# A change to a kernel

A Trainium2 kernel in raw Bass for eight cores. Each change is traced through the code before it is run; then its result is given, and at the end why.

## The inputs

From the reference program:

~~~python
kernel_name = 'mk_sandwich_d1_jaxref_4096_eb784c'
def setup_inputs(seed: int = 0):
    np.random.seed(seed)
    _w = jnp.asarray
    def _L0_attn_setup():
        import jax, jax.numpy as jnp
        import numpy as np
        NUM_Q_HEADS = 32
        NUM_KV_HEADS = 8
        GROUP = NUM_Q_HEADS // NUM_KV_HEADS
        HEAD_DIM = 128
        ROPE_BASE = 10000.0
        def _rope_cos_sin(seq_len, head_dim, dtype):
            inv_freq = 1.0 / ROPE_BASE ** (jnp.arange(0, head_dim, 2, dtype=jnp.float32) / head_dim)
            ang = jnp.arange(seq_len, dtype=jnp.float32)[:, None] * inv_freq[None, :]
            return (jnp.cos(ang).astype(dtype), jnp.sin(ang).astype(dtype))
        def _apply_rope(x, cos, sin):
            x1, x2 = jnp.split(x, 2, axis=-1)
            c = cos[None, :, None, :]
            s = sin[None, :, None, :]
            return jnp.concatenate([x1 * c - x2 * s, x2 * c + x1 * s], axis=-1)
        key = jax.random.key(seed)
        k1, k2, k3 = jax.random.split(key, 3)
        B, S, E = (2, 2048, 4096)
        x = jax.random.normal(k1, (B, S, E), dtype=jnp.float32)
        w_in = jax.random.normal(k2, (6144, E), dtype=jnp.float32) * 0.02
        w_out = jax.random.normal(k3, (E, E), dtype=jnp.float32) * 0.02
        return {'x': x, 'w_in': w_in, 'w_out': w_out}
    _L0_attn_in = _L0_attn_setup()
    def _L0_ffn_setup():
        import jax, jax.numpy as jnp
        import numpy as np
        @jax.custom_vjp
        def ste_sign(w):
            return jnp.sign(w)
        def _ste_fwd(w):
            return (jnp.sign(w), w)
        def _ste_bwd(w, g):
            mask = ((w > -1) & (w < 1)).astype(g.dtype)
            return (g * mask,)
        ste_sign.defvjp(_ste_fwd, _ste_bwd)
        key = jax.random.key(seed)
        k = jax.random.split(key, 6)
        B, S, H, O, E = (4, 2048, 4096, 4096, 8)
        return {'x': jax.random.normal(k[0], (B, S, H), dtype=jnp.float32), 'weight': jax.random.normal(k[1], (O, H), dtype=jnp.float32) * 0.02, 'bias': jax.random.normal(k[2], (O,), dtype=jnp.float32) * 0.02, 'gate_w': jax.random.normal(k[3], (E, H), dtype=jnp.float32) * 0.02, 'in_channel_scale': jax.random.normal(k[4], (E, H), dtype=jnp.float32), 'out_channel_scale': jax.random.normal(k[5], (E, O), dtype=jnp.float32)}
    _L0_ffn_in = _L0_ffn_setup()
    _d = {
        "L0_attn_x": _L0_attn_in["x"],
        "L0_attn_w_in": _L0_attn_in["w_in"],
        "L0_attn_w_out": _L0_attn_in["w_out"],
        "L0_ffn_weight": _L0_ffn_in["weight"],
        "L0_ffn_bias": _L0_ffn_in["bias"],
        "L0_ffn_gate_w": _L0_ffn_in["gate_w"],
        "L0_ffn_in_channel_scale": _L0_ffn_in["in_channel_scale"],
        "L0_ffn_out_channel_scale": _L0_ffn_in["out_channel_scale"],
    }
    _x0 = _d["L0_attn_x"]
    _d["L0_attn_x"] = jax.random.normal(jax.random.fold_in(jax.random.key(seed), 1), (8, 2048, 4096), dtype=_x0.dtype)
    del _x0
    return _d
~~~

## The kernel

This version passes the check below. Parts that the changes do not touch are left out, as marked.

~~~python
import numpy as np
import ml_dtypes
import concourse.bass as bass
import concourse.mybir as mybir
from concourse.bass_utils import run_bass_kernel_spmd
F32 = mybir.dt.float32
BF16 = mybir.dt.bfloat16
FP8 = mybir.dt.float8e4
AF = mybir.ActivationFunctionType
ALU = mybir.AluOpType
AX = mybir.AxisListType
BF16NP = ml_dtypes.bfloat16
E = 4096
S = 2048
D = 128
NQH = 32
NKVH = 8
EPS = 1e-5
ROPE_BASE = 10000.0
ALPHA = float(1.0 / np.sqrt(np.float64(D)))
MARGIN = 72.0
def f_mm(out, lhsT, rhs, start=True, stop=True):
    return lambda e: e.matmul(out, lhsT, rhs, start=start, stop=stop)
def f_tr(out, in_, ident):
    return lambda e: e.transpose(out, in_, ident)
def f_act(out, in_, func, bias=0.0, scale=1.0):
    return lambda e: e.activation(out, in_, func, bias=bias, scale=scale)
def f_sign8(out, in_):
    return lambda e: e.activation(out, in_, AF.Sign, saturate=False)
def f_acc(out, in_, func, bias, scale, accum):
    return lambda e: e.activation(out, in_, func, bias=bias, scale=scale, accum_out=accum)
def f_acopy(out, in_):
    return lambda e: e.copy(out, in_)
def f_tt(out, a, b, op):
    return lambda e: e.tensor_tensor(out, a, b, op=op)
def f_ts(out, a, s1, s2, op0, op1):
    return lambda e: e.tensor_scalar(out, a, s1, s2, op0=op0, op1=op1)
def f_stt(out, a, s, b, op0, op1):
    return lambda e: e.scalar_tensor_tensor(out, a, s, b, op0, op1)
def f_vcopy(out, in_):
    return lambda e: e.tensor_copy(out, in_)
def f_max(out, in_, negate=False):
    return lambda e: e.reduce_max(out, in_, axis=AX.X, negate=negate)
def f_rcp(out, in_):
    return lambda e: e.reciprocal(out, in_)
def f_bst(out, in_):
    return lambda e: e.bn_stats(out, in_)
def f_bag(out, in_):
    return lambda e: e.bn_aggr(out, in_)
def f_set(out, v):
    return lambda e: e.memset(out, v)
def f_dma(out, in_):
    return lambda e: e.dma_start(out=out, in_=in_)
class Prog:
    ENGS = ("sync", "scalar", "vector", "tensor", "gpsimd")
    OWN = {"scalar": "sA", "vector": "sV", "tensor": "sT", "gpsimd": "sP"}
    def __init__(self, nc):
        self.nc = nc
        self.q = {k: [] for k in self.ENGS}
        self.sem = {}
        self.met = {k: {} for k in self.ENGS}
    def count(self, name):
        if name not in self.sem:
            self.sem[name] = [self.nc.alloc_semaphore(name), 0]
        return self.sem[name]
    def put(self, eng, make, waits, name, n):
        pairs = []
        for tok in waits:
            if tok is None:
                continue
            nm, v = tok
# ... lines 72 to 74 left out
            pairs.append((self.sem[nm][0], v))
        tgt = None
        tok = None
        if name is not None:
            s = self.count(name)
            s[1] += n
            tgt = (s[0], n)
            tok = (name, s[1])
        def f(e, make=make, tgt=tgt, pairs=tuple(pairs)):
            for (h, v) in pairs:
                e.wait_ge(h, v)
            i = make(e)
            if tgt is not None:
                i.then_inc(*tgt)
        self.q[eng].append(f)
        return tok
    def pe(self, make, waits=(), sig=False):
        return self.put("tensor", make, waits, "sT" if sig else None, 1)
    def act(self, make, waits=()):
        return self.put("scalar", make, waits, "sA", 1)
    def dve(self, make, waits=()):
        return self.put("vector", make, waits, "sV", 1)
    def load(self, eng, out, in_, name, waits=()):
        return self.put(eng, f_dma(out, in_), waits, name, 16)
    def now(self, *names):
        return [(n, self.sem[n][1]) for n in names if n in self.sem and self.sem[n][1] > 0]
    def wait(self, eng, toks):
        pairs = tuple((self.sem[t[0]][0], t[1]) for t in toks)
        self.q[eng].append(lambda e, pairs=pairs: [e.wait_ge(h, v) for (h, v) in pairs])
class Bank:
    def __init__(self, t):
        self.f = t[:, :]
        self.h = t[:, :].bitcast(BF16)
        self.free = []
class Side:
    def __init__(self, name, gen, a, b, total):
        self.name, self.gen, self.a, self.b, self.total = name, gen, a, b, total
        self.done = 0.0
        self.over = False
    def advance(self, idx):
        if self.over or idx < self.a:
            return
        late = idx >= self.b
        goal = self.total * (idx - self.a) / (self.b - self.a)
        while late or self.done < goal:
            w = next(self.gen, None)
            if w is None:
                self.over = True
                return
            self.done += w
def latest(*lists):
    best = {}
    for toks in lists:
        for tok in toks:
            if tok is not None and best.get(tok[0], 0) < tok[1]:
                best[tok[0]] = tok[1]
    return list(best.items())
def build_program():
    nc = bass.Bass("TRN2", target_bir_lowering=False)
    dt_in = lambda n, s, t: nc.dram_tensor(n, s, t, kind="ExternalInput").ap()
    scr = lambda n, s, t: nc.dram_tensor(n, s, t, kind="Internal").ap()
    xin = dt_in("xin", [S, E], F32)
    wqk = dt_in("wqk", [40, 128, 4096], F32)
    wv = dt_in("wv", [2, 4, 128, 4096], F32)
    wout = dt_in("wout", [8, 4, 128, 4096], F32)
    wffn = dt_in("wffn", [8, 4, 128, 4096], F32)
    gate_in = dt_in("gate_in", [128, 256], F32)
    ics_in = dt_in("ics_in", [128, 1024], F32)
    ocs_in = dt_in("ocs_in", [128, 1024], F32)
    bias_in = dt_in("bias_in", [1, E], F32)
    ident_in = dt_in("ident_in", [128, 128], BF16)
    tri_in = dt_in("tri_in", [128, 128], BF16)
    cos_in = dt_in("cos_in", [128, S], BF16)
    sin_in = dt_in("sin_in", [128, S], BF16)
    out = nc.dram_tensor("out", [S, E], F32, kind="ExternalOutput").ap()
    Qs = scr("Qs", [4, 32, 128, 512], BF16)
    As = scr("As", [4, 128, 32 * 512], BF16)
    out2s = scr("out2s", [S, E], BF16)
    x2s = scr("x2s", [S, E], F32)
    ys = scr("ys", [1024, E], BF16)
    wfs = scr("wfs", [8, 4, 128, 4096], FP8)
    K = 1024
    BASE = 16512
    R0, R1, R2 = BASE, BASE + 32 * K, BASE + 64 * K
    VN = 129
    VBYTES = 8 * 8 * VN * 2
    K0 = BASE + 96 * K
    V0 = K0 + 16 * K
    K1 = V0 + VBYTES
    V1 = K1 + 16 * K
    W0 = V1 + VBYTES
    F0 = W0 + 32 * K
    al = nc.alloc_sbuf_tensor_at
    blk = {n: al(f"blk_{n}", [128, 16384], BF16, offset=o) for n, o in
           (("r0", R0), ("r1", R1), ("r2", R2), ("kv0", K0), ("kv1", K1))}
    k_sb = [al(f"k_sb{i}", [128, 8 * 1024], BF16, offset=o) for i, o in enumerate((K0, K1))]
    v_sb = [al(f"v_sb{i}", [128, 64 * VN], BF16, offset=o) for i, o in enumerate((V0, V1))]
    wsl = [al(f"wsl{i}", [128, 4096], BF16, offset=o) for i, o in enumerate(
        [W0 + i * 8 * K for i in range(4)] + [R2 + 16 * K, R2 + 24 * K])]
    wsg = [al(f"wsg{i}", [128, 4096], FP8, offset=W0 + i * 4 * K) for i in range(8)]
    sgw = [al(f"sgw{i}", [128, 4096], BF16, offset=K1 + i * 12 * K) for i in range(2)]
    sgo = [al(f"sgo{i}", [128, 4096], FP8, offset=K1 + i * 12 * K + 8 * K) for i in range(2)]
    x1 = [al(f"x1_{i}", [128, E], F32, offset=o) for i, o in enumerate((K1, R2, K0))]
    xl1 = [al(f"xl1_{i}", [128, E], BF16, offset=V1 + i * 8 * K) for i in range(2)]
    qb = [al(f"qb{i}", [128, 512], BF16, offset=R1 + i * K) for i in range(4)]
    pt = [al(f"pt{i}", [128, 512], BF16, offset=R1 + (4 + i) * K) for i in range(10)]
    an = [al(f"an{i}", [128, 512], BF16, offset=R1 + (14 + i) * K) for i in range(2)]
    rec = [al(f"rec{i}", [128, 4], F32, offset=R1 + (16 + i) * K) for i in range(2)]
    ast = [al(f"ast{i}", [128, 512], BF16, offset=R1 + (24 + i) * K) for i in range(3)]
    o2a = [al(f"o2a{i}", [128, 512], BF16, offset=R1 + (27 + i) * K) for i in range(4)]
    x5 = al("x5", [128, E], F32, offset=R1)
    o5 = al("o5", [128, E], BF16, offset=R1 + 16 * K)
    ics = al("ics", [128, 1024], BF16, offset=R1 + 24 * K)
    ocs = al("ocs", [128, 1024], BF16, offset=R1 + 26 * K)
    rt = [al(f"rt{i}", [128, 1024], BF16, offset=R1 + (28 + 2 * i) * K) for i in range(2)]
    xfc = [al(f"xfc{i}", [128, 1024], F32, offset=R1 + i * 6 * K) for i in range(4)]
    yfc = [al(f"yfc{i}", [128, 1024], BF16, offset=R1 + i * 6 * K + 4 * K) for i in range(4)]
    xtc = [al(f"xtc{i}", [128, 1024], F32, offset=R1 + i * 4 * K) for i in range(6)]
    xtd = [al(f"xtd{i}", [128, 1024], F32, offset=R2 + i * 4 * K) for i in range(8)]
    yk = al("yk", [128, 8 * 4096], BF16, offset=K0)
    o = F0
    def small(n, shape, t, nbytes):
        nonlocal o
        r = al(n, shape, t, offset=o)
        o += nbytes
        return r
    ident = small("ident", [128, 128], BF16, 256)
    ones = small("ones", [128, 128], BF16, 256)
    tri = small("tri", [128, 128], BF16, 256)
    rsb = small("rsb", [128, 128], BF16, 256)
    bn = small("bn", [128, 96], F32, 384)
    mv = small("mv", [128, 96], F32, 384)
    epsc = small("epsc", [128, 8], F32, 32)
    rsm = small("rsm", [128, 32], F32, 128)
    qmx = small("qmx", [128, 128], F32, 512)
# ... lines 210 to 221 left out
    yt = small("yt", [128, 512], F32, 2 * K)
    osb = [small(f"osb{i}", [128, 512], BF16, K) for i in range(4)]
    bia = small("bia", [128, 512], F32, 2 * K)
    yst = [small(f"yst{i}", [128, 512], BF16, K) for i in range(3)]
    o = p_end + 2048
    o2b = [small(f"o2b{i}", [128, 512], BF16, K) for i in range(8)]
    psum = [nc.alloc_psum_tensor(f"ps{i}", [128, 512], F32) for i in range(8)]
    bank = [Bank(t) for t in psum]
    MB, RB, VB = bank[0:4], bank[4:6], bank[6:8]
    p = Prog(nc)
    pe, act, dve, load = p.pe, p.act, p.dve, p.load
    turn = {"m": 0, "s": 0, "s4": 0}
    def next_m():
        turn["m"] += 1
        return MB[(turn["m"] - 1) % len(MB)]
    def next_s():
        turn["s"] += 1
        return RB[(turn["s"] - 1) % 2]
    def next_s4():
        turn["s4"] += 1
        return bank[4 + (turn["s4"] - 1) % 4]
    tc = [load("sync", d[:, :], s[:, :], f"c{i}") for i, (d, s) in enumerate(
        ((ident, ident_in), (tri, tri_in)))]
    c_eps = dve(f_set(epsc[:, 0:1], EPS))
# ... lines 246 to 248 left out
    def load_tables(tb, free):
        s = tb % 2
        a = load("sync", cosb[s][:, :], cos_in[:, tb * 512:(tb + 1) * 512], f"cos{s}", free)
        b = load("sync", sinb[s][:, :], sin_in[:, tb * 512:(tb + 1) * 512], f"sin{s}", free)
        tabs[tb] = [a, b]
    def rstd_of(c, tok):
        a = act(f_act(mv[:, c + 2:c + 3], mv[:, c + 1:c + 2], AF.Ln, bias=epsc[:, 0:1]), [tok, c_eps])
        return act(f_act(mv[:, c + 3:c + 4], mv[:, c + 2:c + 3], AF.Exp, scale=-0.5), [a])
    def shift_of(c, toks):
        return dve(f_ts(mv[:, c + 4:c + 5], mv[:, c:c + 1], mv[:, c + 3:c + 4], -1.0,
                        ALU.mult, ALU.mult), toks)
    XB = {0: "r0", 1: "r1", 2: "r2", 3: "r0"}
    xt_ready = {0: [], 1: [], 2: [], 3: []}
# ... lines 262 to 267 left out
    def ln1_load(t):
        xi = t % 3 if t < 8 else 0
        loaded[t] = [load("sync", x1[xi][:, c * 1024:(c + 1) * 1024],
                          xin[t * 128:(t + 1) * 128, c * 1024:(c + 1) * 1024],
                          f"x{xi}{c}", x1_free[xi]) for c in range(4)]
# ... lines 273 to 284 left out
        toks = []
# ... lines 286 to 293 left out
        tb, j = t // 4, t % 4
        xl = xl1[t % 2]
        dst = blk[XB[tb]].ap().rearrange("p (a b) -> p a b", b=512)
        tk = None
# ... lines 298 to 314 left out
    groups = []
# ... lines 316 to 322 left out
    F_FIRST = groups.index(("f", 0, (0, 1)))
    def w_source(g, s):
        kind, i, _ = groups[g]
        if kind == "q":
            return wqk[i * 4 + s]
        if kind == "k":
            return wqk[32 + i * 4 + s]
        return {"v": wv, "o": wout}[kind][i, s]
    def slot(g, c):
        return [[0, 1, 2, 3], [4, 5, 0, 1]][g][c] if g < 2 else (c + 2) % 4
    def chunk(g, c):
        if g < F_FIRST:
            return wsl[slot(g, c)]
        return wsg[(g - F_FIRST) % 2 * 4 + c]
    w_tok = {}
    calls = {}
    step = [0]
    def at(idx, f):
        calls.setdefault(idx, []).append(f)
    def w_load(g, c, free):
        if g < F_FIRST:
            w_tok[g, c] = load("gpsimd", chunk(g, c)[:, :], w_source(g, c), f"w{slot(g, c)}", free)
        else:
            i = groups[g][1]
            w_tok[g, c] = load("gpsimd", chunk(g, c)[:, :], wfs[i, c], f"ws{(g - F_FIRST) % 2 * 4 + c}",
                               free + [sg_tok[i, c]])
# ... lines 349 to 367 left out
        def fetch(n):
            if n < 32:
                got[n] = load("gpsimd", sgw[n % 2][:, :], wffn[n // 4, n % 4], f"sgw{n % 2}", w_free[n % 2])
# ... lines 371 to 395 left out
    norm_tok = {}
    def rope(b, tok, kind, h, tb):
        s = tb % 2
        n = nrope["u"] % 3
        nrope["u"] += 1
        a = dve(f_tt(t1[:, :], b.f, cosb[s][:, :], ALU.mult), [tok] + tabs[tb] + t_free[0])
        dve(f_tt(t2[0:64, :], b.f[64:128, :], sinb[s][64:128, :], ALU.mult))
        c = dve(f_tt(t2[64:128, :], b.f[0:64, :], sinb[s][0:64, :], ALU.mult))
        b.free = [c]
        if kind == "q":
            qs = nrope["q"] % 2
            nrope["q"] += 1
            dst = qst[qs][:, :]
            d = dve(f_tt(dst, t1[:, :], t2[:, :], ALU.add), [a, c] + qst_free[qs])
            col = qmx[:, tb * 32 + h:tb * 32 + h + 1]
        else:
            off = h * 1024 + (tb % 2) * 512
            dst = k_sb[tb // 2][:, off:off + 512]
            d = dve(f_tt(dst, t1[:, :], t2[:, :], ALU.add), [a, c] + kv_over[tb // 2])
            k_ready[tb // 2] = [d]
            col = kmx[:, tb * 8 + h:tb * 8 + h + 1]
        t_free[0] = [d]
        due = []
        def square():
            if not due:
                due.append(act(f_act(qsq[n][:, :], dst, AF.Square), [d] + qsq_free[n]))
                if kind == "q":
                    q_tok[tb, h] = load("sync", Qs[tb, h], dst, f"qs{qs}", [d])
                    qst_free[qs] = [q_tok[tb, h], due[0]]
        at(step[0] + 5, square)
        def norm():
            square()
            nbk = next_m()
            tk = pe(f_mm(nbk.f, ones[:, :], qsq[n][:, :]), [due[0], c_one] + nbk.free, sig=True)
            qsq_free[n] = [tk]
            nbk.free = [dve(f_max(col, nbk.f), [tk])]
            norm_tok[tb] = nbk.free
        norm_due.append(norm)
    def flush_norms(keep=0):
        while len(norm_due) > keep:
            norm_due.pop(0)()
    xuse = {}
    def pass_qk(g, kind, i, tb, last):
        x = blk[XB[tb]]
        for s in range(4):
            b = next_m()
            tk = None
            for ec in range(32):
                w = ()
                if ec == 0:
                    w = b.free + [w_tok[g, s]] + xt_ready[tb]
                tk = pe(f_mm(b.f, chunk(g, s)[:, ec * 128:(ec + 1) * 128], x[:, ec * 512:(ec + 1) * 512],
                             ec == 0, ec == 31), w, sig=(ec == 31))
                if ec == 19:
                    flush_norms(1)
                if ec == 31:
                    xuse["x", tb] = [tk]
                if ec % 4 == 3:
                    yield 1
            if last:
                w_next(g, s, [tk])
            rope(b, tk, kind, i * 4 + s, tb)
    a_tok = {}
    def pass_c(g, kind, i, tb, last, c_inner, before=None):
        x = blk[{"v": XB, "o": AB, "f": FB}[kind][tb]]
        flush_norms()
        bs = [next_m() for _ in range(4)]
        order = [(c, j) for c in range(4) for j in range(4)]
        if c_inner:
            order = [(c, j) for j in range(4) for c in range(4)]
        for c, j in order:
            b = bs[j]
            if c == 0 and before:
                before(tb * 4 + j)
            if kind == "f" and c == 2:
                out_scale(i, tb, j)
            tk = None
            for q in range(8):
                ec = c * 8 + q
                w = []
                if q == 0:
                    w = [w_tok[g, c]] + (xt_tile[tb * 4 + j] if kind == "v" else a_tok[kind, tb][c])
                    if c == 0:
                        w = w + b.free
                tk = pe(f_mm(b.f, x[:, ec * 512 + j * 128:ec * 512 + (j + 1) * 128],
                             chunk(g, c)[:, q * 512:(q + 1) * 512], ec == 0, ec == 31), w, sig=(q == 7))
                if q == 7:
                    xuse["x" if kind == "v" else kind, tb] = [tk]
                if q % 4 == 3:
                    yield 1
            if j == 3 and last:
                w_next(g, c, [tk])
            if c == 3:
                {"v": evac_v, "o": evac_o, "f": evac_f}[kind](i, tb, j, b, tk)
    def evac_v(i, tb, j, b, tk):
        off = (((tb % 2) * 4 + j) * 8 + i * 4) * VN
        dst = v_sb[tb // 2][:, off:off + 4 * VN].rearrange("p (a b) -> p a b", b=VN)[:, :, 0:128]
        ev = act(f_acopy(dst, b.f.rearrange("p (a b) -> p a b", b=128)), [tk] + kv_over[tb // 2])
        b.free = [ev]
        v_ready[tb // 2] = [ev] + v_one[tb // 2]
    v_one = {}
    def ones_in(half):
        col = v_sb[half].ap().rearrange("p (a b) -> p a b", b=VN)[:, :, 128:129]
        v_one[half] = [dve(f_set(col, 1.0), kv_over[half])]
    AB = {0: "r2", 1: "r0", 2: "r2", 3: "r0"}
    FB = {0: "kv0", 1: "kv1", 2: "r2", 3: "r0"}
# ... lines 502 to 504 left out
    def evac_o(i, tb, j, b, tk):
        t = tb * 4 + j
        k, bufs = ("a", o2a) if tb < 2 else ("b", o2b)
        n = o2_n[k] % len(bufs)
        o2_n[k] += 1
        ev = act(f_acopy(bufs[n][:, :], b.f), [tk] + o2_free.get((k, n), []))
        b.free = [ev]
        st = load("sync", out2s[t * 128:(t + 1) * 128, i * 512:(i + 1) * 512], bufs[n][:, :],
                  f"o2{k}{n}", [ev])
        o2_free[k, n] = [st]
        o2_tok[t] = latest(o2_tok[t], [st])
    nb_tok = {}
    def bound(tb):
# ... lines 518 to 520 left out
        if tb:
            w = [dve(f_tt(kc, kc, kmx[:, (tb - 1) * 8:tb * 8], ALU.max), w)]
        a = dve(f_ts(klg[:, :], kc, 1e-18, 1.0, ALU.max, ALU.mult), w + nb_tok.get(tb - 1, []))
        b = dve(f_ts(q, q, 1e-18, 1.0, ALU.max, ALU.mult), w)
        a = act(f_act(klg[:, :], klg[:, :], AF.Ln), [a])
        b = act(f_act(q, q, AF.Ln), [b])
        q3 = q.rearrange("p (a b) -> p a b", b=4)
        c = dve(f_tt(q3, q3, klg[:, :].unsqueeze(2).broadcast_to([128, 8, 4]), ALU.add), [a, b])
        c = act(f_act(q, q, AF.Exp, scale=0.5), [c])
        c = dve(f_ts(q, q, -ALPHA, MARGIN, ALU.mult, ALU.add), [c])
        nb_tok[tb] = [dve(f_ts(q, q, 0.0, 0.0, ALU.min, ALU.add), [c])]
    LAG = 3
# ... lines 533 to 537 left out
    as_tok = {}
    r1_over = [[]]
    att = {"pt": 0}
    heads = [(tb, h) for tb in range(4) for h in range(NQH)]
    q_in = {}
    def q_load(k):
        if k < len(heads):
            n = k % 4
            q_in[k] = load("sync", qb[n][:, :], Qs[heads[k][0], heads[k][1]], f"qb{n}",
                           [q_tok[heads[k]]] + qb_free[n] + r1_over[0])
    def attention(lo, hi):
# ... lines 549 to 581 left out
        def values(it):
# ... lines 583 to 585 left out
            v = v_sb[kc // 8][:, vo:vo + VN]
            tk = None
            opened = set()
            for n in list(range(j + 1, 4)) + [j]:
                vb = VB[n // 2]
                first = kc == 0 and n // 2 not in opened
                opened.add(n // 2)
                w = [ex] + v_ready[kc // 8]
                if kc == 0:
                    w = w + vb.free
                if n == j:
                    w = w + [mk]
                tk = pe(f_mm(vb.f[:, (n % 2) * VN:(n % 2 + 1) * VN], pt[s][:, n * 128:(n + 1) * 128], v,
                             first, n % 2 == 1 and kc == 4 * tb + n), w, sig=(n == j))
            pt_free[s] = [tk]
            if kc - 4 * tb in (1, 3):
                scaled(k, (kc - 4 * tb) // 2, tk)
        def scaled(k, m, tk):
            vb = VB[m]
            v3 = vb.f[:, 0:2 * VN].rearrange("p (a b) -> p a b", b=VN)
            rc3 = rec[k % 2][:, 2 * m:2 * m + 2].unsqueeze(2)
            rc = dve(f_rcp(rc3, v3[:, :, 128:129]), [tk] + rec_free[k % 2])
            nv = dve(f_tt(an[k % 2][:, m * 256:(m + 1) * 256].rearrange("p (a b) -> p a b", b=128),
                          v3[:, :, 0:128], rc3.broadcast_to([128, 2, 128]), ALU.mult),
                     [tk, rc] + an_free[k % 2])
            vb.free = [nv]
            norm[k] = nv
        def turned(k):
            tb, h = heads[k]
            b = next_s()
            tk = None
            for n in range(4):
                tk = pe(f_tr(b.h[:, n * 128:(n + 1) * 128], an[k % 2][:, n * 128:(n + 1) * 128], ident[:, :]),
                        ([norm[k]] + b.free) if n == 0 else (), sig=(n == 3))
            an_free[k % 2] = [tk]
            rec_free[k % 2] = [norm[k]]
            n = k % 3
            ev = dve(f_vcopy(ast[n][:, :], b.h[:, 0:512]), [tk] + ast_free[n])
            b.free = [ev]
            st = load("sync", As[tb, :, h * 512:(h + 1) * 512], ast[n][:, :], f"as{n}", [ev])
            ast_free[n] = [st]
            as_tok[tb] = latest(as_tok.get(tb, []), [st])
# ... lines 628 to 633 left out
        n = 0
        while n < len(items) or todo:
            if n < len(items):
                scores(items[n])
            for f in todo.pop(n, ()):
                f()
            yield 0.3 + (512 - items[min(n, len(items) - 1)][4] * 128) / 512
            n += 1
    def att_total(tbs):
        return sum(32 * ((4 * tb) * 1.3 + 4 * 0.3 + 2.5) for tb in tbs) + 6
    def load_at(tb, over):
        b = blk[AB[tb]]
        a_tok["o", tb] = [[load("sync", b[:, c * 4096:(c + 1) * 4096], As[tb, :, c * 4096:(c + 1) * 4096],
                                f"at{tb % 2}{c}", as_tok[tb] + over)] for c in range(4)]
    x2_tok = {}
    x5_free = [[]]
    o5_free = [[]]
    cst = {}
    rt_tok = {}
    ev3 = {}
    def load_consts():
        cst["g"] = load("gpsimd", gate[:, :], gate_in[:, :], "cg", r1_over[0])
        cst["i"] = load("gpsimd", ics[:, :], ics_in[:, :], "ci", r1_over[0])
        cst["o"] = load("gpsimd", ocs[:, :], ocs_in[:, :], "co", r1_over[0])
    ln23_in = {}
    def ln23_x(t):
        rows = slice(t * 128, (t + 1) * 128)
        ln23_in["x", t] = [load("sync", x5[:, c * 1024:(c + 1) * 1024], xin[rows, c * 1024:(c + 1) * 1024],
                                f"x5{c}", x5_free[0]) for c in range(4)]
    def ln23_o(t):
        ln23_in["o", t] = load("sync", o5[:, :], out2s[t * 128:(t + 1) * 128, :], "o5",
                               o2_tok[t] + o5_free[0])
    def ln23(t, more):
        tb, j = t // 4, t % 4
        half = t // 8
        rows = slice(t * 128, (t + 1) * 128)
        od, xd = ln23_in["o", t], ln23_in["x", t]
        bo, c0, d0 = (t % 2) * 48, (4 + t % 2) * 8, (6 + t % 2) * 8
        st = None
        for k in range(8):
            st = dve(f_bst(bn[:, bo + k * 6:bo + k * 6 + 6], o5[:, k * 512:(k + 1) * 512]), [od])
            yield 0.8
        ag = dve(f_bag(mv[:, c0:c0 + 2], bn[:, bo:bo + 48]), [st])
        yield 1.5
        r = rstd_of(c0, ag)
# ... lines 679 to 683 left out
        for c in range(5):
            if c < 4:
                cs = slice(c * 1024, (c + 1) * 1024)
                xa[c] = act(f_act(x5[:, cs], x5[:, cs], AF.Identity, bias=mv[:, c0 + 4:c0 + 5]), [sh, xd[c]])
                yield 1.3
            if c:
                cs = slice((c - 1) * 1024, c * 1024)
                v = dve(f_stt(x5[:, cs], o5[:, cs], mv[:, c0 + 3:c0 + 4], x5[:, cs], ALU.mult, ALU.add),
                        [xa[c - 1], r])
                yield 1.3
                xs.append(load("sync", x2s[rows, cs], x5[:, cs], f"x2{c - 1}", [v]))
                for q in (c * 2 - 2, c * 2 - 1):
                    st = dve(f_bst(bn[:, bo + q * 6:bo + q * 6 + 6], x5[:, q * 512:(q + 1) * 512]), [v])
# ... lines 697 to 703 left out
        for c in range(4):
            cs = slice(c * 1024, (c + 1) * 1024)
            nv.append(dve(f_ts(o5[:, cs], x5[:, cs], mv[:, d0:d0 + 1], mv[:, d0 + 3:d0 + 4],
                               ALU.subtract, ALU.mult), [r, ag]))
            yield 0.8
        x5_free[0] = xs + [nv[3]]
# ... lines 710 to 712 left out
        dst = blk[FB[tb]].ap().rearrange("p (a b) -> p a b", b=512)
        tk = None
        evs = []
        for c in range(4):
            b = next_s()
            for q in range(8):
                ec = c * 8 + q
                tk = pe(f_tr(b.h[:, q * 128:(q + 1) * 128], o5[:, ec * 128:(ec + 1) * 128], ident[:, :]),
                        ([nv[c]] + b.free) if q == 0 else (), sig=(q == 7))
            d = dst[:, c * 8:(c + 1) * 8, j * 128:(j + 1) * 128]
            ev = act(f_acopy(d, b.h.rearrange("p (a b) -> p a b", b=128)), [tk] + f_over[tb])
            b.free = [ev]
            evs.append(ev)
            yield 1.5
        o5_free[0] = [tk]
        ev3[t] = evs
        if more:
            ln23_o(t + 1)
        yield 1.5
        x = blk[FB[tb]]
        b = next_s()
        for ec in range(32):
            tk = pe(f_mm(b.f[:, 0:8], x[:, ec * 512 + j * 128:ec * 512 + (j + 1) * 128],
                         gate[:, ec * 8:(ec + 1) * 8], ec == 0, ec == 31),
                    ([cst["g"], evs[3]] + b.free) if ec == 0 else (), sig=(ec == 31))
        yield 1
        mx = dve(f_max(rsm[:, 8:9], b.f[:, 0:8], negate=True), [tk])
        yield 0.5
        ex = act(f_acc(rsm[:, 0:8], b.f[:, 0:8], AF.Exp, rsm[:, 8:9], 1.0, rsm[:, 9:10]), [mx])
        b.free = [ex]
        yield 1
        rc = dve(f_rcp(rsm[:, 10:11], rsm[:, 9:10]), [ex])
        r4 = rsb[:, :].rearrange("p (a b) -> p a b", b=32)[:, :, 0:8]
        rb = dve(f_ts(r4, rsm[:, 0:8].unsqueeze(1).broadcast_to([128, 4, 8]), rsm[:, 10:11], 1.0,
                      ALU.mult, ALU.mult), [rc, c_rsb])
        yield 2
        b = next_s()
        tk = pe(f_tr(b.h[:, 0:128], rsb[:, :], ident[:, :]), [rb] + b.free, sig=True)
        ev = act(f_acopy(rt[half][:, (t % 8) * 128:(t % 8 + 1) * 128], b.h[:, 0:128]), [tk] + r1_over[0])
        b.free = [ev]
        rt_tok[tb] = [ev]
        yield 2
    T23 = 8 * 0.8 + 3 + 8 * 1.3 + 8 * 0.8 + 3 + 4 * 0.8 + 2 + 4 * 1.5 + 1.5 + 6.5
    def in_scale(tb):
        x = blk[FB[tb]]
        toks = [[] for _ in range(4)]
        to = (tb % 2) * 512
        for ec in range(32):
            b = next_s()
            g, n = ec // 8, ec % 8
            pr = slice(g * 32, g * 32 + 32)
            tk = pe(f_mm(b.f, ics[pr, n * 128:(n + 1) * 128], rt[tb // 2][pr, to:to + 512]),
                    [cst["i"]] + rt_tok[tb] + b.free, sig=True)
            v = dve(f_tt(x[:, ec * 512:(ec + 1) * 512], x[:, ec * 512:(ec + 1) * 512], b.f, ALU.mult),
                    [tk] + ev3[tb * 4 + 3])
            b.free = [v]
            toks[g] = [v]
            yield 1
        a_tok["f", tb] = toks
    f_over = {0: [], 1: [], 2: [], 3: []}
    def ln23_side(tbs):
        ln23_x(tbs[0] * 4)
        ln23_o(tbs[0] * 4)
        yield 14
        for tb in tbs:
            for j in range(4):
                yield from ln23(tb * 4 + j, j < 3 or tb == tbs[0])
            yield from in_scale(tb)
    osb_tok = {}
    osb_free = [[] for _ in osb]
    yst_free = [[] for _ in yst]
    ys_tok = {t: [] for t in range(8)}
    bia_tok = [None]
    bia_free = [[]]
    fin = {"os": 0, "y": 0}
    ystat = {}
    ybn_free = [[]]
    def load_bias(i):
        bia_tok[0] = load("sync", bia[:, :], bias_in[0, i * 512:(i + 1) * 512].partition_broadcast(128),
                          "bia", bia_free[0])
    def out_scale(i, tb, j):
        if j == 0 and tb != 1:
            load_bias(i)
        g = i // 2
        pr = slice(g * 32, g * 32 + 32)
        n = fin["os"] % 4
        fin["os"] += 1
        b = next_s()
        to = (tb % 2) * 512 + j * 128
        tk = pe(f_mm(b.f, rt[tb // 2][pr, to:to + 128], ocs[pr, (i % 2) * 512:(i % 2) * 512 + 512]),
                [cst["o"]] + rt_tok[tb] + b.free, sig=True)
        ev = act(f_acopy(osb[n][:, :], b.f), [tk] + osb_free[n])
        b.free = [ev]
        osb_tok[tb, j] = (n, ev)
    def evac_f(i, tb, j, b, tk):
        t = tb * 4 + j
        n, ev = osb_tok[tb, j]
        m = dve(f_tt(yt[:, :], b.f, osb[n][:, :], ALU.mult), [tk, ev] + o2_over[0])
        b.free = [m]
        osb_free[n] = [m]
        if tb < 2:
            s = fin["y"] % len(yst)
            fin["y"] += 1
            dst = yst[s][:, :]
            v = dve(f_tt(dst, yt[:, :], bia[:, :], ALU.add), [m, bia_tok[0]] + yst_free[s])
        else:
            dst = yk[:, (t - 8) * 4096 + i * 512:(t - 8) * 4096 + (i + 1) * 512]
            v = dve(f_tt(dst, yt[:, :], bia[:, :], ALU.add), [m, bia_tok[0]])
        bia_free[0] = [v]
        so = (t % 8) * 48 + i * 6
        ystat[t] = dve(f_bst(ybn[:, so:so + 6], dst), [v] + ybn_free[0])
        if tb < 2:
            st = load("sync", ys[t * 128:(t + 1) * 128, i * 512:(i + 1) * 512], dst, f"ys{s}", [v])
            yst_free[s] = [st, ystat[t]]
            ys_tok[t] = latest(ys_tok[t], [st])
        elif i == 7 and t >= 12:
            run(last_norm(t))
    def final_stats(ts):
        for t in ts:
            c0 = (t % 8) * 8
            ag = dve(f_bag(mv[:, c0:c0 + 2], ybn[:, (t % 8) * 48:(t % 8 + 1) * 48]),
                     [ystat[t]] + p.now("sA"))
            r = rstd_of(c0, ag)
            fst[t] = (c0, r, shift_of(c0, [r, ag]))
            ybn_free[0] = [ag]
# ... lines 838 to 840 left out
    def final_half0():
        def fetch(n):
            t, c = n // 4, n % 4
            s = n % 4
            rows, cs = slice(t * 128, (t + 1) * 128), slice(c * 1024, (c + 1) * 1024)
            return (load("sync", xfc[s][:, :], x2s[rows, cs], f"xf{s}",
                         [x2_tok[t][c]] + xf_free[s] + f1_over[0]),
                    load("sync", yfc[s][:, :], ys[rows, cs], f"yf{s}", ys_tok[t] + xf_free[s]))
        got = {n: fetch(n) for n in range(3)}
        yield 2
        for n in range(32):
# ... lines 852 to 855 left out
            c0, r, sh = fst[t]
            a = act(f_act(xfc[s][:, :], xfc[s][:, :], AF.Identity, bias=mv[:, c0 + 4:c0 + 5]),
                    [sh, got[n][0]])
            v = dve(f_stt(xfc[s][:, :], yfc[s][:, :], mv[:, c0 + 3:c0 + 4], xfc[s][:, :],
                          ALU.mult, ALU.add), [a, got[n][1], r])
            st = load("sync", out[t * 128:(t + 1) * 128, c * 1024:(c + 1) * 1024], xfc[s][:, :],
                      f"of{s}", [v])
            xf_free[s] = [st]
# ... lines 864 to 871 left out
    def tail_buf(n):
        if n < 16:
            return "d", n % 8
        return [("c", n - 16), ("d", n - 22), ("c", n - 30)][(n >= 22) + (n >= 30)]
    def tail_fetch(n, free):
        k, s = tail_buf(n)
        t, c = 8 + n // 4, n % 4
        buf = {"c": xtc, "d": xtd}[k][s]
        tail_in[n] = load("gpsimd", buf[:, :], x2s[t * 128:(t + 1) * 128, c * 1024:(c + 1) * 1024],
                          f"xt{k}{s}", [x2_tok[t][c]] + free)
    def last_norm(t):
# ... lines 883 to 904 left out
    def last_norms(ts):
        for t in ts:
            yield from last_norm(t)
    def run(gen):
        for _ in gen:
            pass
# ... lines 911 to 918 left out
    def next_tile(t):
        if t + 3 < 8:
            ln1_load(t + 3)
        if t == 2:
            for c in range(2):
                w_load(1, c, [])
        run(ln1_back(t, "aaaa"))
        if t + 1 < 8:
            run(ln1_front(t + 1))
    def first_over():
        xt_over[2] = x1_free[1] + p.now("sT")
        kv_over[0] = x1_free[2]
        ln1_load(8)
    def ln1_b2():
        for t in range(8, 12):
            yield from ln1_front(t)
            ln1_load(t + 1)
            yield from ln1_back(t, "aaaa")
    def ln1_b3():
        yield from ln1_front(12)
        ln1_load(13)
        yield 10
        yield from ln1_front(13)
        ln1_load(14)
    def ln1_b4():
        xt_over[3] = xuse["x", 0]
        yield from ln1_back(12, "adad")
        yield from ln1_front(14)
        ln1_load(15)
        yield from ln1_back(13, "adad")
        yield 4
        yield from ln1_front(15)
        yield from ln1_back(14, "adad")
        yield from ln1_back(15, "adad")
        kv_over[1] = p.now("sT", "sV")
# ... lines 954 to 966 left out
    def set_r1():
        r1_over[0] = xuse["x", 1]
    def after_attention():
        r1_over[0] = p.now("sT", "sA", "sV", "as0", "as1", "as2", "o2a0", "o2a1", "o2a2", "o2a3")
        x5_free[0] = r1_over[0]
        o5_free[0] = r1_over[0]
        f_over[0] = f_over[1] = p.now("sT")
        load_consts()
    def more_banks():
        MB.extend(VB)
    def o2_gone():
        o2_over[0] = latest(*[o2_free["b", n] for n in range(len(o2b))])
        bia_free[0] = o2_over[0]
        for n in range(len(osb)):
            osb_free[n] = o2_over[0]
        for n in range(len(yst)):
            yst_free[n] = o2_over[0]
    def after_out():
        f_over[2] = xuse["o", 2]
        f_over[3] = xuse["o", 3]
    def after_ln3():
        f1_over[0] = p.now("sT", "sA", "sV", "x20", "x21", "x22", "x23")
        final_stats(range(8))
    def block2_over():
        for n in range(8):
            tail_fetch(n, xuse["f", 2])
    def half0_over():
        free = list(out_tok.values()) + p.now("sA", "sV")
        for n in range(16, 22):
            tail_fetch(n, free)
    def block2_out():
        for n in range(22, 30):
            tail_fetch(n, tail_free["d", n - 22])
    at(130, first_over)
    at(738, lambda: load_tables(2, p.now("sV")))
    at(770, set_r1)
    at(770, lambda: load_tables(3, p.now("sV")))
    at(790, lambda: (bound(0), bound(1)))
    at(1506, lambda: load_at(0, xuse["x", 2]))
    at(1537, lambda: load_at(1, xuse["x", 3]))
    at(1414, lambda: (bound(2), bound(3)))
    at(2018, lambda: load_at(2, xuse["o", 0]))
    at(2050, lambda: load_at(3, xuse["o", 1]))
    at(2046, more_banks)
    at(2056, after_attention)
    at(2561, o2_gone)
    at(2566, after_out)
    at(3080, after_ln3)
    at(3332, block2_over)
    at(3410, half0_over)
    at(3505, block2_out)
    def main():
        for g, (kind, i, tbs) in enumerate(groups):
            for tb in tbs:
                if kind in ("q", "k"):
                    yield from pass_qk(g, kind, i, tb, tb == tbs[-1])
                else:
                    yield from pass_c(g, kind, i, tb, tb == tbs[-1], g == 0 or g == len(groups) - 1,
                                      next_tile if g == 0 else None)
    for sd in sides:
        sd.advance(0)
    for _ in main():
        step[0] += 1
        for f in calls.pop(step[0], ()):
            f()
        for sd in sides:
            sd.advance(step[0])
    p.wait("sync", list(out_tok.values()))
    with nc.Block() as block:
# ... lines 1036 to 1038 left out
        block.tensor(lambda e: [f(e) for f in p.q["tensor"]])
        block.gpsimd(lambda e: [f(e) for f in p.q["gpsimd"]])
    return nc
def stage_shared(w_in, w_out, w_ffn, gate_w, ics, ocs, bias):
    f32 = np.float32
    wt = np.ascontiguousarray(w_in.T)
    wqk = np.empty((40, 128, 4096), f32)
    for fc in range(40):
        blk = wt[:, fc * 128:(fc + 1) * 128].reshape(32, 128, 128)
        wqk[fc] = blk.transpose(1, 0, 2).reshape(128, 4096)
    def stage_w(w):
        n = w.shape[0] // 512
        st = np.empty((n, 4, 128, 8 * 512), f32)
        wtt = np.ascontiguousarray(w.T)
        for b in range(n):
            blk = wtt[:, b * 512:(b + 1) * 512].reshape(32, 128, 512)
            for c in range(4):
                st[b, c] = blk[c * 8:(c + 1) * 8].transpose(1, 0, 2).reshape(128, 8 * 512)
        return st
    def stage_s(m):
        st = np.zeros((4, 32, 1024), f32)
        st[:, 0:8, :] = m.reshape(8, 4, 1024).transpose(1, 0, 2)
        return st.reshape(128, 1024)
    gate_stg = np.ascontiguousarray(
        gate_w.T.reshape(32, 128, 8).transpose(1, 0, 2).reshape(128, 256)).astype(f32)
    inv = ROPE_BASE ** (-np.arange(0, D, 2, dtype=f32) / D)
    ang = np.arange(S, dtype=f32)[:, None] * inv[None, :].astype(f32)
    c = np.cos(ang).astype(f32).T
    s = np.sin(ang).astype(f32).T
    return dict(
        wqk=wqk, wv=stage_w(w_in[5120:6144]), wout=stage_w(w_out), wffn=stage_w(w_ffn),
        gate_in=gate_stg, ics_in=stage_s(ics), ocs_in=stage_s(ocs),
        bias_in=np.ascontiguousarray(bias, f32).reshape(1, E),
        ident_in=np.eye(128, dtype=BF16NP),
        tri_in=np.triu(np.ones((128, 128), f32)).astype(BF16NP),
        cos_in=np.concatenate([c, c], 0).astype(BF16NP),
        sin_in=np.concatenate([s, -s], 0).astype(BF16NP),
    )
def kernel(L0_attn_x, L0_attn_w_in, L0_attn_w_out, L0_ffn_weight, L0_ffn_bias,
           L0_ffn_gate_w, L0_ffn_in_channel_scale, L0_ffn_out_channel_scale):
    x = np.ascontiguousarray(np.asarray(L0_attn_x, dtype=np.float32))
    B = x.shape[0]
    shared = stage_shared(np.asarray(L0_attn_w_in, np.float32),
                          np.asarray(L0_attn_w_out, np.float32),
                          np.asarray(L0_ffn_weight, np.float32),
                          np.asarray(L0_ffn_gate_w, np.float32),
                          np.asarray(L0_ffn_in_channel_scale, np.float32),
                          np.asarray(L0_ffn_out_channel_scale, np.float32),
                          np.asarray(L0_ffn_bias, np.float32))
    nc = build_program()
    in_maps = []
    for b in range(B):
        m = dict(shared)
        m["xin"] = np.ascontiguousarray(x[b])
        in_maps.append(m)
    res = run_bass_kernel_spmd(nc, in_maps, core_ids=list(range(B)))
    return np.stack([res.results[b]["out"] for b in range(B)], axis=0)
~~~

## The check

Each version is built for the chip and then run in the instruction-level simulator with its race detector on. The run must end, and the outputs must be finite and agree with the reference within bounds. A version can fail by a data race, a semaphore race, a deadlock, NaN or inf, wrong values, a read of memory that it has not written, or a refusal by the build. The simulator fills memory that was never written with NaN and refuses most reads of bytes that still belong to an earlier tile.

## Change 1, to the kernel above

~~~diff
--- before.py
+++ after.py
@@ -140,7 +140,7 @@
     wffn = dt_in("wffn", [8, 4, 128, 4096], F32)
     gate_in = dt_in("gate_in", [128, 256], F32)
     ics_in = dt_in("ics_in", [128, 1024], F32)
-    ocs_in = dt_in("ocs_in", [128, 1024], F32)
+    ocs_in = dt_in("ocs_in", [8, 128, 512], F32)
     bias_in = dt_in("bias_in", [1, E], F32)
     ident_in = dt_in("ident_in", [128, 128], BF16)
     tri_in = dt_in("tri_in", [128, 128], BF16)
@@ -185,7 +185,7 @@
     x5 = al("x5", [128, E], F32, offset=R1)
     o5 = al("o5", [128, E], BF16, offset=R1 + 16 * K)
     ics = al("ics", [128, 1024], BF16, offset=R1 + 24 * K)
-    ocs = al("ocs", [128, 1024], BF16, offset=R1 + 26 * K)
+    ocs = [al(f"ocs{i}", [128, 512], BF16, offset=R1 + (26 + i) * K) for i in range(2)]
     rt = [al(f"rt{i}", [128, 1024], BF16, offset=R1 + (28 + 2 * i) * K) for i in range(2)]
     xfc = [al(f"xfc{i}", [128, 1024], F32, offset=R1 + i * 6 * K) for i in range(4)]
     yfc = [al(f"yfc{i}", [128, 1024], BF16, offset=R1 + i * 6 * K + 4 * K) for i in range(4)]
@@ -467,8 +467,10 @@
             b = bs[j]
             if c == 0 and before:
                 before(tb * 4 + j)
-            if kind == "f" and c == 2:
-                out_scale(i, tb, j)
+            if kind == "f" and c == 0 and j == 0 and tb != 1 and g + 1 < len(groups):
+                load_ocs(g + 1)
+            if kind == "f" and c == 2 and j % 2 == 0:
+                out_scale(g, i, tb, j)
             tk = None
             for q in range(8):
                 ec = c * 8 + q
@@ -654,7 +656,7 @@
     def load_consts():
         cst["g"] = load("gpsimd", gate[:, :], gate_in[:, :], "cg", r1_over[0])
         cst["i"] = load("gpsimd", ics[:, :], ics_in[:, :], "ci", r1_over[0])
-        cst["o"] = load("gpsimd", ocs[:, :], ocs_in[:, :], "co", r1_over[0])
+        ocs_free[0] = ocs_free[1] = r1_over[0]
     ln23_in = {}
     def ln23_x(t):
         rows = slice(t * 128, (t + 1) * 128)
@@ -735,12 +737,10 @@
             tk = pe(f_mm(b.f[:, 0:8], x[:, ec * 512 + j * 128:ec * 512 + (j + 1) * 128],
                          gate[:, ec * 8:(ec + 1) * 8], ec == 0, ec == 31),
                     ([cst["g"], evs[3]] + b.free) if ec == 0 else (), sig=(ec == 31))
-        yield 1
         mx = dve(f_max(rsm[:, 8:9], b.f[:, 0:8], negate=True), [tk])
-        yield 0.5
         ex = act(f_acc(rsm[:, 0:8], b.f[:, 0:8], AF.Exp, rsm[:, 8:9], 1.0, rsm[:, 9:10]), [mx])
         b.free = [ex]
-        yield 1
+        yield 2.5
         rc = dve(f_rcp(rsm[:, 10:11], rsm[:, 9:10]), [ex])
         r4 = rsb[:, :].rearrange("p (a b) -> p a b", b=32)[:, :, 0:8]
         rb = dve(f_ts(r4, rsm[:, 0:8].unsqueeze(1).broadcast_to([128, 4, 8]), rsm[:, 10:11], 1.0,
@@ -757,17 +757,21 @@
         x = blk[FB[tb]]
         toks = [[] for _ in range(4)]
         to = (tb % 2) * 512
-        for ec in range(32):
-            b = next_s()
-            g, n = ec // 8, ec % 8
-            pr = slice(g * 32, g * 32 + 32)
-            tk = pe(f_mm(b.f, ics[pr, n * 128:(n + 1) * 128], rt[tb // 2][pr, to:to + 512]),
-                    [cst["i"]] + rt_tok[tb] + b.free, sig=True)
-            v = dve(f_tt(x[:, ec * 512:(ec + 1) * 512], x[:, ec * 512:(ec + 1) * 512], b.f, ALU.mult),
-                    [tk] + ev3[tb * 4 + 3])
-            b.free = [v]
-            toks[g] = [v]
-            yield 1
+        for n in range(8):
+            for g0 in (0, 2):
+                bs = [next_s(), next_s()]
+                tk = None
+                for g, b in zip((g0, g0 + 1), bs):
+                    pr = slice(g * 32, g * 32 + 32)
+                    tk = pe(f_mm(b.f, ics[pr, n * 128:(n + 1) * 128], rt[tb // 2][pr, to:to + 512]),
+                            [cst["i"]] + rt_tok[tb] + bs[0].free + bs[1].free, sig=(g != g0))
+                for g, b in zip((g0, g0 + 1), bs):
+                    ec = g * 8 + n
+                    v = dve(f_tt(x[:, ec * 512:(ec + 1) * 512], x[:, ec * 512:(ec + 1) * 512], b.f, ALU.mult),
+                            [tk] + ev3[tb * 4 + 3])
+                    b.free = [v]
+                    toks[g] = [v]
+                yield 2
         a_tok["f", tb] = toks
     f_over = {0: [], 1: [], 2: [], 3: []}
     def ln23_side(tbs):
@@ -787,23 +791,31 @@
     fin = {"os": 0, "y": 0}
     ystat = {}
     ybn_free = [[]]
+    ocs_tok = [None, None]
+    ocs_free = [[], []]
+    def load_ocs(g):
+        n = g % 2
+        ocs_tok[n] = load("gpsimd", ocs[n][:, :], ocs_in[groups[g][1]], f"co{n}", ocs_free[n])
     def load_bias(i):
         bia_tok[0] = load("sync", bia[:, :], bias_in[0, i * 512:(i + 1) * 512].partition_broadcast(128),
                           "bia", bia_free[0])
-    def out_scale(i, tb, j):
+    def out_scale(g, i, tb, j):
         if j == 0 and tb != 1:
             load_bias(i)
-        g = i // 2
-        pr = slice(g * 32, g * 32 + 32)
-        n = fin["os"] % 4
-        fin["os"] += 1
-        b = next_s()
-        to = (tb % 2) * 512 + j * 128
-        tk = pe(f_mm(b.f, rt[tb // 2][pr, to:to + 128], ocs[pr, (i % 2) * 512:(i % 2) * 512 + 512]),
-                [cst["o"]] + rt_tok[tb] + b.free, sig=True)
-        ev = act(f_acopy(osb[n][:, :], b.f), [tk] + osb_free[n])
-        b.free = [ev]
-        osb_tok[tb, j] = (n, ev)
+        bs = [next_s(), next_s()]
+        tk = None
+        for n, b in zip((j, j + 1), bs):
+            pr = slice(n * 32, n * 32 + 32)
+            to = (tb % 2) * 512 + n * 128
+            tk = pe(f_mm(b.f, rt[tb // 2][pr, to:to + 128], ocs[g % 2][pr, :]),
+                    [ocs_tok[g % 2]] + rt_tok[tb] + bs[0].free + bs[1].free, sig=(n != j))
+        ocs_free[g % 2] = [tk]
+        for n, b in zip((j, j + 1), bs):
+            k = fin["os"] % 4
+            fin["os"] += 1
+            ev = act(f_acopy(osb[k][:, :], b.f), [tk] + osb_free[k])
+            b.free = [ev]
+            osb_tok[tb, n] = (k, ev)
     def evac_f(i, tb, j, b, tk):
         t = tb * 4 + j
         n, ev = osb_tok[tb, j]
@@ -1010,6 +1022,7 @@
     at(2046, more_banks)
     at(2056, after_attention)
     at(2561, o2_gone)
+    at(2548, lambda: load_ocs(F_FIRST))
     at(2566, after_out)
     at(3080, after_ln3)
     at(3332, block2_over)
@@ -1059,6 +1072,8 @@
         st = np.zeros((4, 32, 1024), f32)
         st[:, 0:8, :] = m.reshape(8, 4, 1024).transpose(1, 0, 2)
         return st.reshape(128, 1024)
+    ocs_st = np.zeros((8, 4, 32, 512), f32)
+    ocs_st[:, :, 0:8, :] = np.asarray(ocs, f32).reshape(8, 8, 512).transpose(1, 0, 2)[:, None]
     gate_stg = np.ascontiguousarray(
         gate_w.T.reshape(32, 128, 8).transpose(1, 0, 2).reshape(128, 256)).astype(f32)
     inv = ROPE_BASE ** (-np.arange(0, D, 2, dtype=f32) / D)
@@ -1067,7 +1082,7 @@
     s = np.sin(ang).astype(f32).T
     return dict(
         wqk=wqk, wv=stage_w(w_in[5120:6144]), wout=stage_w(w_out), wffn=stage_w(w_ffn),
-        gate_in=gate_stg, ics_in=stage_s(ics), ocs_in=stage_s(ocs),
+        gate_in=gate_stg, ics_in=stage_s(ics), ocs_in=ocs_st.reshape(8, 128, 512),
         bias_in=np.ascontiguousarray(bias, f32).reshape(1, E),
         ident_in=np.eye(128, dtype=BF16NP),
         tri_in=np.triu(np.ones((128, 128), f32)).astype(BF16NP),
~~~

### Trace

1. Hunks in order.
   - `ocs_in` becomes `[8, 128, 512]`.
   - `ocs` becomes two `[128, 512]` BF16 tiles at R1+26K and R1+27K.
   - `pass_c` calls `load_ocs(g + 1)` at c=0, j=0, and calls `out_scale` only for even j, now passing g.
   - `load_consts` drops the "co" load and seeds `ocs_free`.
   - `ln23` moves its yields so that none falls between the gate matmul and `b.free = [ex]`.
   - `in_scale` works on pairs of row strips with two banks from `next_s`.
   - `load_ocs` is new, with semaphores co0 and co1.
   - `out_scale` issues two matmuls per call.
   - `at(2548, ...)` performs the first load.
   - The host stages `ocs_st`.

2. Host layout. `ocs.reshape(8, 8, 512)` has axes (expert, block i, column). The transpose gives (i, expert, column), and `[:, None]` broadcasts over four strips into `ocs_st[:, :, 0:8, :]`. After the reshape, row n*32+e of block i holds ocs[e, i*512:...], and rows 8 to 31 of each strip are zero. The old matmul used strip i//2 and column half i%2, which is the same 512 columns for expert e. `rt` carries the routing weights in four strips, since `r4` broadcasts to `[128, 4, 8]` before the transpose. Any strip n therefore gives the same product, and values are unchanged. The `wout`/`wffn` staging is untouched.

3. SBUF bytes. Each new tile is 512*2 = 1 KiB, so the two cover R1+26K to R1+28K, exactly the old `ocs`. `ics` ends at 26K and `rt[0]` starts at 28K. `xfc`/`yfc` and `xtc` end at 24K. The last earlier owners are `ast[2]` (26K) and `o2a[0]` (27K). `after_attention` builds `r1_over` from sT, sA, sV, the three as counters and the four o2a counters, and then runs `load_consts`, which seeds both `ocs_free` entries with that list. The first load at 2548 comes after 2056 and waits on all of it.

4. How often does `load_ocs` fire per group? Every pass yields 32 steps. Ten q/k groups over four blocks, two v groups and eight o groups make 80 passes, so f starts at 2560. `after_ln3` at 3080 fits the (0,1) groups ending at 3072, and `block2_over` at 3332 fits block 2 ending at 3328. So f runs as eight groups of (0,1), eight of block 2 alone, and eight of block 3 alone. The lines building `groups` are left out, but these constants fix that order. The condition `tb != 1` is then true once per group, like the bias load.

5. Double buffering, first trips. At 2548 group F loads n = F%2. When F starts at 2560, F+1 loads into the other tile, free by `r1_over`. F's `out_scale` calls wait on `ocs_tok[F%2]`, value 16 on its counter, and set `ocs_free[F%2]` to their last token. When F+1 starts, F+2 is loaded into F's tile behind F's last PE token; program construction has already passed F's tb=1, j=2 call. A middle trip such as F+9 (block 2) overwrites the tile of F+8 for F+10 in the same way. The last group has `g + 1 < len(groups)` false, so nothing stale is loaded and no index overruns.

6. Could two loads on one counter confuse a wait? Load g+2 raises co from 16 to 32 only after a PE token later than every PE wait for 16. Two DMAs never share one counter in flight, which is the condition the Trainium skill's DMA page demands. The F32 to BF16 cast is issued from gpsimd, where that page allows casts. In the gpsimd queue the load waits only for tokens of earlier construction, so the weight loads behind it cannot form a cycle.

7. Banks in `out_scale`. `next_s` alternates between banks 4 and 5, so two consecutive calls always return both. Matmul n=0 writes one bank from strip 0, n=1 the other from strip 1; then strips 2 and 3. Both matmuls wait for both banks' free lists, read before either is reassigned. Only the second is signalled. Can the ScalarE copy of the first bank run before its matmul ends? The TensorE page says matmuls start and complete in program order, and a single increment on the last one is sound even with different row tiles. The different-row-tile hazard concerns one bank, and here the banks differ. Each matmul is its own start/stop group, so clearing bits in banks 4 and 5 does not touch the open accumulations in MB, which are banks 0-3 plus 6-7 after `more_banks`.

8. Does every `osb_tok[tb, j]` exist before `evac_f`? In the usual order, (2,0) makes j=0 and 1, (2,2) makes 2 and 3, and all evacuations occur at c=3. In the last group j is outer: (2,0) makes 0 and 1 before (3,0); (2,2) makes 2 and 3 before (3,2). Slots k cycle through four, and each slot's previous reader has been recorded in `osb_free` by the preceding four evacuations. `load_bias` still runs at j=0.

9. Taking both banks at once is dangerous if anybody holds one across a yield, because its `free` would be stale. In the printed part of `ln23`, transpose banks get `b.free` before the yield, and the routing transpose likewise. The gate bank was the exception: it yielded between the matmul and `ex`. The diff removes those yields and turns the `yield 1` after `b.free = [ex]` into `yield 2.5`, so the advance total stays 1+0.5+1. `mx` and `ex` keep their waits. The attention generator, whose `scores` is left out, is done before `more_banks` hands its VB banks away at 2046, and paired use begins only after 2056.

10. `in_scale`. For n=0, g0=0: ec 0 and 8; g0=2: ec 16 and 24. At n=3: ec 3, 11, 19, 27. At n=7: ec 7, 15, 23, 31. All 32 are covered once. `ics[pr, n*128...]` has the old indexing. Each DVE multiply waits for the second matmul, and `b.free` is set before `yield 2`. Sixteen yields of 2 keep the total at 32. `toks[g]` ends at ec = 8g+7, the last on sV for that quarter, so `a_tok["f", tb][c]` still covers chunk c. VectorE reads one PSUM and one SBUF input, which is legal.

11. Names. `load_ocs`, `ocs_tok` and `ocs_free` are closures defined before `main` or any side runs, and no printed line still reads `cst["o"]`. One extra counter is added.

12. Weighing. Nothing printed leaves an access open. The riskiest one is the paired write of both RB banks while the LN side also draws from them; `b.free = [ex]` before the moved `yield 2.5`, together with `bs[0].free + bs[1].free`, orders it. What remains uncertain is the left-out lines. The forecast is a pass.

Verdict before the run: it passes the check (chance of passing: 88 in 100).

### Result

The version passed the check. It also gave the right result on a Trainium2 chip.

## Why change 1 passed

A near version failed with a data race:

~~~text
PsumBankConflict: PSUM bank conflict (core 0): DVE READ(ps4) and the earlier PE WRITE(ps4) both use PSUM bank 4, partitions 0-31, and nothing orders them: the earlier instruction is PE instruction #19776 and engine DVE is only synchronized with PE instructions through #19774.
Prior Instruction I-35896 :  PE Matmult out=[dt.float32@ps4_set:[[512, 128], [1, 512]]] in=[dt.bfloat16@ocs0_103_set+16384:[[512, 32], [1, 512]], dt.bfloat16@rt0_105_set+32896:[[1024, 32], [1, 128]]] start_tensor_calc=True stop_tensor_calc=True tile_size=(32, 128) tile_position=(32, 0)  update:S[sT]++1
[cut]
~~~

From that version to this one:

~~~diff
--- before.py
+++ after.py
@@ -738,10 +738,8 @@
                          gate[:, ec * 8:(ec + 1) * 8], ec == 0, ec == 31),
                     ([cst["g"], evs[3]] + b.free) if ec == 0 else (), sig=(ec == 31))
-        yield 1
         mx = dve(f_max(rsm[:, 8:9], b.f[:, 0:8], negate=True), [tk])
-        yield 0.5
         ex = act(f_acc(rsm[:, 0:8], b.f[:, 0:8], AF.Exp, rsm[:, 8:9], 1.0, rsm[:, 9:10]), [mx])
         b.free = [ex]
-        yield 1
+        yield 2.5
         rc = dve(f_rcp(rsm[:, 10:11], rsm[:, 9:10]), [ex])
         r4 = rsb[:, :].rearrange("p (a b) -> p a b", b=32)[:, :, 0:8]
~~~

`out_scale` now draws both RB banks with `bs = [next_s(), next_s()]` and builds its waits from `bs[0].free + bs[1].free` at that moment. It runs from `main`, while `ln23` is a side generator drawing from the same two banks. So it could most easily break where `ln23` yields while it holds a bank whose `free` still names the previous user.

In the near version the gate bank is such a place: `yield 1` follows the gate matmuls, `yield 0.5` follows `mx`, and only then comes `b.free = [ex]`. An `out_scale` call built in that gap takes the same bank with stale waits. The message fits: a PE matmul reading `ocs0` and `rt0` at `tile_position=(32, 0)` writes ps4 as PE instruction #19776, and a DVE READ of ps4 is synchronised with PE only through #19774. That read is likely `mx = dve(f_max(rsm[:, 8:9], b.f[:, 0:8], negate=True), [tk])`, which waits on the earlier gate matmul; the message does not name its line.

In this version no yield separates the gate matmuls from `b.free = [ex]`, so any later draw waits for `ex`, which follows `mx`. The rule, two engines on one bank and quadrant must be ordered, comes from the message and from the Trainium skill's PSUM page.

The trace in hindsight. The forecast was right. Step 9 decided it: "The gate bank was the exception: it yielded between the matmul and `ex`", and the removed yields close that gap. Recounted: 80 passes of 32 steps put f at 2560, sixteen yields of 2 keep 32, and 1+0.5+1 equals 2.5. Step 4 rested on the left-out lines that build `groups`, and step 9 saw only the printed part of `ln23`. The simulator pass settles the doubt about those left-out lines for the check, and the separate chip run gave the right result.

To carry over. When a change makes a helper draw several rotating PSUM banks at once, check every generator sharing that rotation for a yield between its draw of a bank and the line that records the bank's last reader.
